# A change to a kernel

A Trainium2 kernel in raw Bass. Each change is traced through the code before it is run; then its result is given, and at the end why.

## The inputs

From the reference program:

~~~python
kernel_name = 'mk_seq_postln_d1_jaxref_r8_f9eae1'
_drawn_inputs = setup_inputs
def setup_inputs(seed: int=0):
    np.random.seed(seed)
    _w = jnp.asarray
    def _L0_attn_setup():
        import jax, jax.numpy as jnp
        import numpy as np
        import math
        B, S, HID = (2, 500, 128)
        H, W, STRIDE = (16, 64, 32)
        D = HID // H
        key = jax.random.key(seed)
        ks = jax.random.split(key, 10)
        std = 0.02
        inp = {'hidden_states': jax.random.normal(ks[0], (B, S, HID), dtype=jnp.float32), 'Wq': jax.random.normal(ks[1], (HID, HID), dtype=jnp.float32) * std, 'bq': jnp.zeros((HID,), dtype=jnp.float32), 'Wk': jax.random.normal(ks[2], (HID, HID), dtype=jnp.float32) * std, 'bk': jnp.zeros((HID,), dtype=jnp.float32), 'Wv': jax.random.normal(ks[3], (HID, HID), dtype=jnp.float32) * std, 'bv': jnp.zeros((HID,), dtype=jnp.float32), 'Wo': jax.random.normal(ks[4], (HID, HID), dtype=jnp.float32) * std, 'bo': jnp.zeros((HID,), dtype=jnp.float32), 'pos_bias': jax.random.normal(ks[5], (H, W, W), dtype=jnp.float32) * std}
        return inp
    _L0_attn_in = _L0_attn_setup()
    def _L0_ffn_setup():
        import jax, jax.numpy as jnp
        import numpy as np
        TOP_K = 2
        key = jax.random.key(seed)
        k0, k1, k2, k3, k4 = jax.random.split(key, 5)
        B, S, D, H, E = (4, 256, 128, 256, 8)
        x = jax.random.normal(k0, (B, S, D), dtype=jnp.float32)
        router_w = jax.random.normal(k1, (E, D), dtype=jnp.float32) * D ** (-0.5)
        w_gate = jax.random.normal(k2, (E, D, H), dtype=jnp.float32) * D ** (-0.5)
        w_up = jax.random.normal(k3, (E, D, H), dtype=jnp.float32) * D ** (-0.5)
        w_down = jax.random.normal(k4, (E, H, D), dtype=jnp.float32) * H ** (-0.5)
        return {'x': x, 'router_w': router_w, 'w_gate': w_gate, 'w_up': w_up, 'w_down': w_down}
    _L0_ffn_in = _L0_ffn_setup()
    _d = {'L0_attn_hidden_states': _L0_attn_in['hidden_states'], 'L0_attn_Wq': _L0_attn_in['Wq'], 'L0_attn_bq': _L0_attn_in['bq'], 'L0_attn_Wk': _L0_attn_in['Wk'], 'L0_attn_bk': _L0_attn_in['bk'], 'L0_attn_Wv': _L0_attn_in['Wv'], 'L0_attn_bv': _L0_attn_in['bv'], 'L0_attn_Wo': _L0_attn_in['Wo'], 'L0_attn_bo': _L0_attn_in['bo'], 'L0_attn_pos_bias': _L0_attn_in['pos_bias'], 'L0_ffn_router_w': _L0_ffn_in['router_w'], 'L0_ffn_w_gate': _L0_ffn_in['w_gate'], 'L0_ffn_w_up': _L0_ffn_in['w_up'], 'L0_ffn_w_down': _L0_ffn_in['w_down']}
    _x0 = _d['L0_attn_hidden_states']
    _d['L0_attn_hidden_states'] = jax.random.normal(jax.random.fold_in(jax.random.key(seed), 1), (32, 256, 128), dtype=_x0.dtype)
    del _x0
    return _d
def setup_inputs(seed=0):
    import zlib
    import numpy as np
    out = dict(_drawn_inputs(seed))
    spreads = {'L0_attn_bq': (0.0, 0.8),
     'L0_attn_bk': (0.0, 2.0),
     'L0_attn_bv': (0.0, 0.1),
     'L0_attn_bo': (0.0, 0.1)}
    factors = {'L0_attn_Wq': 7.716, 'L0_attn_Wk': 7.525, 'L0_attn_pos_bias': 26.638}
    for name, (base, spread) in spreads.items():
        noise = np.random.default_rng([zlib.crc32(name.encode()), seed]).standard_normal(out[name].shape)
        drawn = base * np.exp(spread * noise) if base else spread * noise
        out[name] = jnp.asarray(drawn.astype(out[name].dtype))
    for name, factor in factors.items():
        out[name] = (out[name] * factor).astype(out[name].dtype)
    return out
~~~

## The kernel

This version passes the check below. Parts that the changes do not touch are left out, as marked.

~~~python
from contextlib import ExitStack
import math
import concourse.bass as bass
from concourse import mybir
F32 = mybir.dt.float32
F32R = mybir.dt.float32r
F16 = mybir.dt.float16
BF16 = mybir.dt.bfloat16
U32 = mybir.dt.uint32
I32 = mybir.dt.int32
ALU = mybir.AluOpType
ACT = mybir.ActivationFunctionType
AX_X = mybir.AxisListType.X
P = 128
B, S, DM = 32, 256, 128
H, W, STRIDE = 16, 64, 32
D = DM // H
E, HID = 8, 256
# ... lines 19 to 21 left out
SCALE = 1.0 / float(D) ** 0.5
STEPS = B // 2
TOK = 2 * S
# ... lines 25 to 46 left out
G = 4
C = 4
BY_POOL = (3, 5, 7, 9, 11, 13)
ROUNDS = [(0,), (1,)] + [(n, n + 1) for n in range(2, CHUNKS - 2, 2)] + [(CHUNKS - 2,), (CHUNKS - 1,)]
DEEP = 8
def round_of(k):
    return [n for n, ks in enumerate(ROUNDS) if k in ks][0]
UNITS = [(0, 64), (128, 192), (256, 320), (384, 448), (32, 96), (160, 416), (288, 352)]
NU = len(UNITS)
# ... lines 56 to 62 left out
def build(nc, x, wq, bq, wk, bk, wv, bv, wo, bo, bias, bias_t, rw_t, wg, wu, wd, out):
    scratch = nc.dram_tensor("scratch", (2, 2, 4, C, D * G, TOK), F16, kind="Internal").ap()
# ... lines 65 to 69 left out
    with ExitStack() as ctx:
        def sb(name, shape, dt=F32):
            return ctx.enter_context(nc.sbuf_tensor(name, shape, dt))
        def sem(name):
            return ctx.enter_context(nc.semaphore(name))
# ... lines 75 to 91 left out
        b_q, b_k, b_v, b_qs = (sb(n, [P, 1]) for n in ("b_q", "b_k", "b_v", "b_qs"))
        b_o = sb("b_o", [P, P])
        bias_hl = sb("bias_hl", [P, 2, 1024], F16)
        wgu_sb = sb("wgu_sb", [P, E, 2, 2 * HID])
        wd_sb = sb("wd_sb", [P, E, 2, P])
# ... lines 97 to 104 left out
        def sb(name, shape, dt=F32):
            return attention.enter_context(nc.sbuf_tensor(name, shape, dt))
# ... lines 107 to 109 left out
        qk_f = sb("qk_f", [P, 2, TOK])
        qk_hl = sb("qk_hl", [P, 2, 2, TOK], F16)
        v_sb = sb("v_sb", [P, 2, NU, H, 2, D + 1])
        neg_max = sb("neg_max", [P, 2, 2, NU, H // 2])
        maxt_sb = sb("maxt_sb", [NU * H, P], BF16)
        max_rows = sb("max_rows", [P, NU * H // 2, 64], BF16)
        prob = sb("prob", [P, 2, 1024])
# ... lines 117 to 141 left out
        def reuse(tile, taken_up, *shape):
            n = math.prod(shape)
            part = tile[:, taken_up[0]:taken_up[0] + n]
            taken_up[0] += n
            return part.rearrange("p (a b) -> p a b", b=shape[1]) if len(shape) == 2 else part
        products_in = ExitStack()
        blocks = products_in.enter_context(nc.sbuf_tensor("blocks", [P, 2, 2, G, 4, TOK], F16))
        stack = products_in.enter_context(nc.sbuf_tensor("stack", [P, 2, 2, G, TOK], F16))
        final_y = blocks[:, :, :, :, :, :].rearrange("p m n g j t -> p (m n g j t)").bitcast(F32).rearrange(
            "p (n t c d) -> p n t c d", t=TT, c=TOP, d=DM)
        products_in.close()
        w_slot = sb("w_slot", [P, WBUF, 2, 2 * HID], F32R)
# ... lines 154 to 161 left out
        qk_free = qk_f[:, :, :].rearrange("p n t -> p (n t)")
        hl_free = qk_hl[:, :, :, :].rearrange("p n h t -> p (n h t)").bitcast(F32)
# ... lines 164 to 176 left out
        qk_in, bqk_in, consts_in = sem("qk_in"), sem("bqk_in"), sem("consts_in")
        ident_made, v_cleared = sem("ident_made"), sem("v_cleared")
        bias_in = sem("bias_in")
# ... lines 180 to 187 left out
        qk_ps, qk_copied = sem("qk_ps"), sem("qk_copied")
        v_ps, v_copied = sem("v_ps"), sem("v_copied")
        halves = sem("halves")
# ... lines 191 to 195 left out
        cleared = sem("cleared")
        rows_cleared = sem("rows_cleared")
        s_ready, max_done = sem("s_ready"), sem("max_done")
        maxt_ps, maxt_ready, rows_in = sem("maxt_ps"), sem("maxt_ready"), sem("rows_in")
        st_ready, exp_done, pv_done = sem("st_ready"), sem("exp_done"), sem("pv_done")
# ... lines 201 to 205 left out
        w_in, rw_in = sem("w_in"), sem("rw_in")
# ... lines 207 to 219 left out
        N_QK, N_CONST = 2, 4
        LINKS = 16
        def after(eng, semaphore, count):
            if not isinstance(count, int) or count > 0:
                eng.wait_ge(semaphore, count)
        def settle(eng):
            eng.nop(nofuse=True)
        def there(k):
            return not isinstance(k, int) or k < STEPS
        def all_steps(eng, step):
            for i in range(STEPS):
                step(i, i % 2, i == 0, i == STEPS - 1)
        def scratch_free(eng, k):
            after(eng, s_stacked, 80 * (k - 1))
            settle(eng)
            after(eng, t_stacked, 80 * (k - 1))
            settle(eng)
        def store_half(eng, k, par, n, copies=range(C)):
            eng.wait_ge(halves, 4 * k + 2 * n + 2)
            eng.nop(nofuse=True)
            for c in copies:
                part = c % 2 if n == 0 else c // 2
                eng.dma_start(scratch[par, n, :, c, :, :].rearrange("j r t -> r j t"),
                              qk_hl[:, n, part, :]).then_inc(scratched, 16)
# ... lines 244 to 249 stand in the diff
            nc.gpsimd.wait_ge(rows_made, k + 1)
            settle(nc.gpsimd)
        def scatter(k, n):
            nc.gpsimd.indirect_dma_start(slots, bass.IndirectOffsetOnAxis(ap=slot_at[:, k % 2, n:n + 1], axis=0),
                                         rows_sb[:, k % 2, n // TT, n % TT, :], None).then_inc(scattered[k % 2], 16)
        def ranks_ps(k):
            return bank[1 if there(k + 2) else 0][:, HALF:2 * HALF]
        def residual_ps(k):
            if there(k + 1):
                return [(quarter_ps[:, :, 0:WIDE], 0, TT)]
            return [(bank[0][:, 0:3 * WIDE].rearrange("p (t c) -> p t c", c=WIDE), 0, 3),
                    (o_ps[:, HALF:HALF + WIDE].unsqueeze(1), 3, TT)]
        def table_value(eng, table, s, largest):
            return eng.value_load(table[0:1, s:s + 1], min_val=0, max_val=largest)
# ... lines 264 to 268 left out
        def sb(name, shape, dt=F32):
            return ctx.enter_context(nc.sbuf_tensor(name, shape, dt))
# ... lines 271 to 274 left out
        y_sb = sb("y_sb", [P, 4, TT, DM])
        with nc.Block() as block:
            @block.sync
            def _(sp):
                def load(k):
                    after(sp, xt_ps, k + 1 - XDEEP)
                    settle(sp)
                    after(sp, xb_ready, k + 1 - XDEEP)
                    settle(sp)
                    sp.dma_start(x_sb[:, k % XDEEP, :, :], x_steps[k]).then_inc(x_in[k % XDEEP], 16)
                load(0)
                for n, src in enumerate((wq, wk)):
                    sp.dma_start(qk_f[:, n, 0:P], src).then_inc(qk_in, 16)
# ... lines 288 to 302 stand in the diff
                    store_half(sp, k, par, 1)
                def landed(k):
                    sp.wait_ge(scratched, 16 * 2 * C * (k + 1))
                    settle(sp)
                def stacks(k, par, n, signal, js=range(4)):
# ... lines 308 to 314 stand in the diff
                    for j in js:
                        block_in(sp, par, n, j, signal)
                def stacks_s(k, par):
                    after(sp, s_ready, NU * (k - 1))
                    settle(sp)
                    stacks(k, par, 0, s_stacked)
                def stacks_t(k, par):
# ... lines 322 to 338 stand in the diff
                    if there(i + 1):
                        stacks_t(i + 1, 1 - par)
                    if there(i + 2):
                        halves_out(i + 2, par)
                    if there(i + 2):
# ... lines 344 to 351 stand in the diff
                stacks_t(0, 0)
                load(2)
# ... lines 354 to 362 stand in the diff
                    settle(sp)
                    for n in range(SPARE):
                        at = E * REGION + n * HALF
                        sp.dma_start(slots[at:at + HALF, :].rearrange("(p t) c -> p t c", p=P),
                                     fill[:, n, :, :]).then_inc(filled, 16)
                def expert_fills():
                    sp.wait_ge(fill_made, 3)
                    sp.wait_ge(tables_begun, 1)
                    settle(sp)
                    for e in range(E):
                        at = sp.value_load(fill_at[0:1, e:e + 1], min_val=REGION * e, max_val=REGION * e + N_TOK)
                        sp.dma_start(slots[bass.ds(at, HALF), :].rearrange("(p t) c -> p t c", p=P),
                                     fill[:, e, :, :]).then_inc(filled, 16)
# ... lines 376 to 381 left out
                sp.wait_ge(st_ready, NU * (STEPS - 1))
# ... lines 383 to 405 left out
            def _(pool):
# ... lines 407 to 417 left out
                    link(pool.affine_select(out=fold_f[:, :], in_=fold_f[:, :], compare_op=ALU.not_equal, fill=1.0,
                                            base=base, pattern=[[-1, P]], channel_multiplier=1))
                link(pool.tensor_copy(fold[:, :], fold_f[:, :]))
                windows = half[:, :].rearrange("p (a q) -> p a q", a=2)
                link(pool.memset(half[:, :], 0.0))
                link(pool.affine_select(out=windows, in_=windows, compare_op=ALU.not_equal, fill=1.0, base=0,
                                        pattern=[[-1, 2], [0, 64]], channel_multiplier=1))
                pool.affine_select(out=windows, in_=windows, compare_op=ALU.not_equal, fill=1.0, base=-64,
                                   pattern=[[-1, 2], [0, 64]], channel_multiplier=1).then_inc(first_constants, 1)
                pool.wait_ge(first_constants, 1)
                def add_bias(k, par):
                    pool.wait_ge(x_in[k % XDEEP], 16 * (k // XDEEP + 1))
                    after(pool, res_done, k - 1)
# ... lines 431 to 439 stand in the diff
                        pool.wait_ge(halves, 4 * k + 2 * n + 1)
                        pool.tensor_tensor(qk_hl[:, n, 1, :], qk_f[:, n, :], qk_hl[:, n, 0, :], ALU.subtract).then_inc(halves, 1)
                def deviation(k):
                    pool.wait_ge(mv_done, k + 1)
                    settle(pool)
                    pool.tensor_scalar(ve[:, :], mean_var[:, :, 1], EPS, None, ALU.add).then_inc(ve_done, 1)
                    pool.wait_ge(ve_done, k + 1)
                    after(pool, x1_done, k)
                    settle(pool)
                    pool.tensor_tensor(rstd[:, :], ve[:, :], minus_half[:, :], ALU.pow).then_inc(rstd_done, 1)
                def powers(k):
                    pool.wait_ge(neg_done, k + 1)
                    settle(pool)
                    pool.tensor_tensor(expo[:, :], euler[:, :], neg_top[:, :], ALU.pow).then_inc(expo_done, 1)
                def table_constants():
                    pool.wait_ge(halves, 4 * STEPS)
# ... lines 456 to 464 left out
                def make_fill():
                    pool.wait_ge(st_ready, NU * (STEPS - 1))
# ... lines 467 to 480 left out
                def step(i, par, first, last):
                    if i >= 3:
                        pool.wait_ge(st_ready, NU * i + 1)
                        settle(pool)
                        scatter(i - 3, NU)
                    if there(i + 2):
                        split(i + 2)
# ... lines 488 to 492 left out
                    if there(i + 1):
                        add_bias(i + 1, 1 - par)
# ... lines 495 to 511 left out
                        for n in range(TT, TOP * TT):
                            scatter(i - 2, n)
                        make_fill()
                        routed(i - 1)
                        for n in range(TOP * TT):
                            scatter(i - 1, n)
                    elif i >= 2:
                        for u in range(4, NU):
                            behind(i, u)
                            scatter(i - 2, u)
                link(pool.memset(v_sb[:, :, :, :, :, :], 0.0))
                for a in range(2):
                    for par in range(2):
# ... lines 525 to 533 stand in the diff
                               allow_small_or_imprecise_dtypes=True))
                link(pool.memset(ones[:, :], 1.0))
                link(pool.affine_select(out=tri[:, :], in_=ones[:, :], compare_op=ALU.is_gt, fill=0.0, base=0,
                                        pattern=[[1, P]], channel_multiplier=-1))
                for par in range(2):
# ... lines 539 to 544 stand in the diff
                for n, shares in enumerate(SHARES):
                    for q in range(4):
                        link(pool.tensor_scalar(diag[32 * q:32 * q + 32, q // 2, n, :], fold_f[32 * q:32 * q + 32, 0:64],
                                                shares[q % 2], None, ALU.mult))
                pool.memset(member[:, :, :], 0.0).then_inc(constants, 1)
                pool.wait_ge(constants, 1)
                all_steps(pool, step)
                for s in range(SLOT_CHUNKS):
                    results_out(s)
                    if s == 0:
                        deviation(STEPS - 1)
                    if s == 4:
                        powers(STEPS - 1)
# ... lines 558 to 567 left out
                def powers2(r, ks):
                    n, at = len(ks), slice(ks[0] % DEEP, ks[0] % DEEP + len(ks))
# ... lines 570 to 578 left out
                pool.wait_ge(halves_made, 1)
                for r, ks in enumerate(ROUNDS):
                    for k in ROUNDS[r + 1] if r + 1 < len(ROUNDS) else ():
                        if k in BY_POOL:
                            choices(k)
                    powers2(r, ks)
            @block.scalar
            def _(act):
                act.wait_ge(qk_in, 16 * N_QK)
                for n, w in enumerate((w_q, w_k)):
                    act.copy(w[:, :].rearrange("p (r j) -> p r j", j=4),
                             qk_f[:, n, 0:P].rearrange("p (j r) -> p r j", j=4)).then_inc(w_turned, 1)
                def xt_copy(k, par):
# ... lines 592 to 599 stand in the diff
                def values_of(par, units, quarter, a, src, tiles, rows=32):
                    dst = slice(32 * quarter, 32 * quarter + rows)
                    return act.copy(v_sb[dst, par, units, :, a, 0:D],
                                    quarter_ps[32 * src:32 * src + rows, tiles, 0:P].rearrange("p t (h d) -> p t h d", d=D))
                def v_copy(k, par, part):
                    if part == 0:
                        act.wait_ge(v_ps, k + 1)
                        after(act, pv_done, NU * (k - 1))
                        act.copy(x_logit[:, k % 2, :, :], quarter_ps[:, :, DM:WIDE])
                        for a in range(2):
                            values_of(par, slice(0, TT), 2 * a, a, 2 * a, slice(0, TT), 64)
                    elif part == 1:
                        for quarter in range(2):
                            values_of(par, slice(TT, NU), quarter, 0, quarter + 1, slice(0, 3))
                    else:
                        values_of(par, slice(4, 7, 2), 2, 1, 3, slice(0, 3, 2))
                        values_of(par, slice(4, 7, 2), 3, 1, 0, slice(1, 4, 2))
                        values_of(par, slice(5, 6), 2, 1, 1, slice(3, 4))
                        values_of(par, slice(5, 6), 3, 1, 2, slice(3, 4)).then_inc(v_copied, 1)
# ... lines 619 to 622 left out
                def norm(k, ts):
# ... lines 624 to 627 left out
                    for t in ts:
                        last = act.activation(rows_sb[:, k % 2, 0, t, 0:DM], res[:, t, :], ACT.Identity,
                                              bias=shift1[:, t:t + 1], scale=rstd[:, t:t + 1])
                    if ts[-1] == TT - 1:
                        last.then_inc(x1_done, 1)
                def ctx_copy(k):
                    act.wait_ge(ctx_done, NU * (k + 1))
                    after(act, wo_ps, k)
                    act.activation(ctxt_sb[:, :], ctx_ps[:, :], ACT.Identity, bias=b_v[:, :], scale=1.0).then_inc(ctxt_ready, 1)
                def step(i, par, first, last):
                    if not first:
                        ctx_copy(i - 1)
                    for u in range(NU):
                        act.wait_ge(st_ready, NU * i + u + 1)
                        after(act, pv_done, NU * i + u - 1)
                        act.activation(prob[:, (par + u) % 2, :], turned_scores(i, u)[:, :, :].rearrange("p b c -> p (b c)"),
                                       ACT.Exp).then_inc(exp_done, 1)
                        if u == 0 and first:
                            xt_copy(2, 0)
                        if u == (1 if first else 0) and there(i + 2):
                            qk_copy(i + 2)
                        if 2 <= u < 5 and there(i + 1):
                            v_copy(i + 1, 1 - par, u - 2)
# ... lines 651 to 658 left out
                    if there(i + 3):
                        xt_copy(i + 3, 1 - par)
                def weights_high(e):
                    if e == 0:
                        act.wait_ge(w_in, 48)
                    act.copy(wgu_sb[:, e, 0, :].bitcast(F32R), wgu_sb[:, e, 1, :]).then_inc(w_high, 1)
                def expert_of(s):
                    return table_value(act, expert_at, s, E - 1)
                def weights_in(s, e):
                    after(act, up_ps, s + 1 - WBUF)
                    settle(act)
                    act.copy(w_slot[:, s % WBUF, :, :], wgu_sb[:, e, :, :]).then_inc(w_ready, 1)
                def high(s):
                    act.wait_ge(xt2_ps, s + 1)
                    after(act, up_ps, s + 1 - HBUF)
                    settle(act)
                    act.copy(x_hi[:, s % HBUF, :], turned_ps(s)).then_inc(x_high, 1)
                def silu(s):
                    act.wait_ge(gate_ps, s + 1)
                    after(act, h_done, s - 1)
                    act.activation(silu_sb[:, s % 2, :], (score_ps, scoret_ps)[s % 2][:, 0, :], ACT.Silu).then_inc(silu_done, 1)
                xt_copy(0, 0)
                act.wait_ge(bqk_in, 32)
# ... lines 682 to 702 stand in the diff
                ctx_copy(STEPS - 1)
                high(1)
                weights_in(1, expert_of(1))
                for s in range(SLOT_CHUNKS):
                    if s + 2 < SLOT_CHUNKS:
                        if s + 2 == FIRST:
                            act.wait_ge(tables, 2)
                        e = expert_of(s + 2)
                    silu(s)
                    if s + 2 < SLOT_CHUNKS:
                        high(s + 2)
                        weights_in(s + 2, e)
                    if s in (5, 6):
                        norm(STEPS - 1, (0, 1) if s == 5 else (2, 3))
                for n in range(RBUF):
                    act.wait_ge(result_out[n], 16 * HT * len(range(n, SLOT_CHUNKS, RBUF)))
                    settle(act)
                for k in range(AHEAD):
                    act.dma_start(final_y[:, k, :, :, :].rearrange("p t c d -> p (t c d)"),
                                 results_steps[k]).then_inc(final_in[k], 16)
                for k in range(CHUNKS):
                    act.wait_ge(shift2_done, round_of(k) + 1)
                    after(act, y_out[k % 4], 16 * (k // 4))
                    for t in range(TT if k < CHUNKS - 1 else 2):
                        last = act.activation(y_sb[:, k % 4, t, :], total_sb[:, k % DEEP, t, :], ACT.Identity,
                                              bias=shift2[:, k % DEEP, t:t + 1], scale=rstd2[:, k % DEEP, t:t + 1])
# ... lines 729 to 744 stand in the diff
                dve.tensor_tensor(bias_hl[64:128, 1, :], prob[64:128, 1, :], bias_hl[64:128, 1, :],
                                  ALU.subtract).then_inc(dve_made, 1)
                dve.memset(ctxt_sb[:, 2 * P:3 * P], 1.0).then_inc(sums_made, 1)
                dve.wait_ge(sums_made, 1)
                dve.wait_ge(rw_in, 32)
# ... lines 750 to 756 stand in the diff
                                      AX_X, ALU.max, negate=True).then_inc(max_done, 1)
                def max_copy(k):
                    dve.wait_ge(maxt_ps, k + 1)
                    after(dve, rows_in, 32 * k)
                    dve.tensor_copy(maxt_sb[:, :], bank[0][0:NU * H, 0:P]).then_inc(maxt_ready, 1)
                def normalise(i, par, u):
                    n = NU * i + u
                    dve.wait_ge(pv_done, n + 1)
                    o = o_ps[:, 0:144].rearrange("p (h a d) -> p h a d", h=8, a=2)
                    dve.reciprocal(recip[:, :, :], o[:, :, :, D]).then_inc(recip_done, 1)
                    dve.wait_ge(recip_done, n + 1)
                    after(dve, ctx_done, n - 1)
                    dve.tensor_tensor(o_sb[:, (par + u) % 2, :, :, :].rearrange("p a h d -> p h a d"), o[:, :, :, 0:D],
# ... lines 770 to 802 left out
                def top_a(k):
# ... lines 804 to 810 left out
                    link(dve.tensor_tensor(logit[:, :, :], sum_logit[:, :, :], mean_logit[:, :, :], ALU.subtract), k, 2)
# ... lines 812 to 906 left out
                def weights_low(e):
                    dve.wait_ge(w_high, e + 1)
                    settle(dve)
                    dve.tensor_tensor(wgu_sb[:, e, 1, :], wgu_sb[:, e, 1, :], wgu_sb[:, e, 0, :],
                                      ALU.subtract).then_inc(w_low, 1)
# ... lines 912 to 916 left out
                def count_known(par):
# ... lines 918 to 921 left out
                    tied(dve.tensor_tensor(taken, counts[:, par, :], region, ALU.subtract))
# ... lines 923 to 937 left out
                def count_rest(par):
                    dve.tensor_copy(fill_at[:, :], counts[:, par, :]).then_inc(tables_begun, 1)
                    tied(dve.scalar_tensor_tensor(out=taken, in0=counts[:, par, :], scalar=float(HALF - 1), in1=region,
                                                  op0=ALU.add, op1=ALU.subtract))
# ... lines 942 to 947 left out
                def count_done():
                    tied(dve.tensor_tensor(ahead, full, cum, ALU.subtract))
# ... lines 950 to 952 left out
                def count_left():
                    tied(dve.tensor_reduce(rem, over, AX_X, ALU.add))
                    tied(dve.tensor_tensor(rem, rem, first_of[:, 0:E], ALU.subtract))
                    tied(dve.tensor_tensor(rise, first_of[:, 0:E], first_of[:, 1:E + 1], ALU.subtract))
# ... lines 957 to 982 left out
                def low(s):
# ... lines 984 to 986 left out
                    dve.tensor_tensor(x_lo[:, s % HBUF, :], turned_ps(s), x_hi[:, s % HBUF, :].bitcast(F32),
                                      ALU.subtract).then_inc(x_low, 1)
# ... lines 989 to 992 left out
                    dve.tensor_tensor(h_sb[:, s % HBUF, :, :].rearrange("p c t -> p (c t)"), silu_sb[:, s % 2, :],
                                      (score_ps, scoret_ps)[s % 2][:, 1, :], ALU.mult).then_inc(h_done, 1)
                def scale(s):
                    dve.wait_ge(y_ps, s + 1)
                    after(dve, result_out[s % RBUF], 16 * HT * (s // RBUF))
                    settle(dve)
                    y = (o_ps, ctx_ps)[s % 2]
                    dve.tensor_copy(result_at[s % RBUF][:, :], xin[:, s % XBUF, :, DM + 1])
                    for t in range(HT):
                        last = dve.scalar_tensor_tensor(out=scaled_sb[:, s % RBUF, t, :], in0=y[:, t * P:(t + 1) * P],
                                                        scalar=xin[:, s % XBUF, t, DM:DM + 1], in1=xin[:, s % XBUF, t, 0:DM],
                                                        op0=ALU.mult, op1=ALU.add)
                    last.then_inc(scaled, 1)
# ... lines 1006 to 1011 stand in the diff
                for s in range(SLOT_CHUNKS):
                    if s >= LATE:
                        scale(s - LATE)
                    hidden(s)
                    if s + 2 < SLOT_CHUNKS:
                        low(s + 2)
                    if s == 0:
                        residual(STEPS - 1, 1)
                        deviations(STEPS - 1)
                    if s == 4:
                        shift_x1(STEPS - 1)
                    if s == 8:
                        second_rows(STEPS - 1)
# ... lines 1025 to 1058 left out
                def shift(r, ks):
                    at = slice(ks[0] % DEEP, ks[0] % DEEP + len(ks))
# ... lines 1061 to 1067 left out
                for r, ks in enumerate(ROUNDS):
# ... lines 1069 to 1090 left out
                for t in range(2, TT):
                    last = dve.tensor_scalar(y_sb[:, k % 4, t, :], total_sb[:, k % DEEP, t, :], mv2[:, k % DEEP, t, 0:1],
                                             rstd2[:, k % DEEP, t:t + 1], ALU.subtract, ALU.mult)
                last.then_inc(last_rows, 1)
            @block.tensor
            def _(pe):
                pe.wait_ge(ident_made, 1)
                def turn_x(k, par):
                    pe.wait_ge(x_in[k % XDEEP], 16 * (k // XDEEP + 1))
                    if k == 1:
                        pe.wait_ge(qk_copied, 2)
                    elif k >= 2:
# ... lines 1103 to 1107 left out
                def project_qk(k, par):
                    after(pe, maxt_ready, k - 1)
                    pe.wait_ge(xt_ready, k + 1)
                    if k == 1:
                        pe.wait_ge(qk_copied, 2)
                    for n, w in enumerate((w_q, w_k)):
# ... lines 1114 to 1116 left out
                def router_products():
                    pe.wait_ge(rw_in, 32)
                    pe.wait_ge(wo_turned, 1)
                    pe.wait_ge(sums_made, 2)
                    for n, part in enumerate((0, 2, 1)):
                        last = pe.matmul(o_ps[:, n * E:(n + 1) * E], ctxt_sb[:, part * P:(part + 1) * P], w_v[:, DM:WIDE],
# ... lines 1123 to 1136 left out
                def project_v(k, par):
                    if k >= 2:
                        pe.wait_ge(res_done, k - 1)
                    else:
                        pe.wait_ge(qk_copied, 2 * (k + 2))
# ... lines 1142 to 1145 left out
                def products(ps, par, u, a_of, b_of):
                    for g in range(G):
                        for n in range(2):
                            k = slice(64 * n, 64 * n + 64)
                            for a in range(2):
                                t0 = UNITS[u][a]
                                last = pe.matmul(ps[64 * a:64 * a + 64, n, 2 * g * W:2 * (g + 1) * W],
                                                 stack[k, par, a_of, g, t0:t0 + W],
                                                 blocks[k, par, b_of, g, 2 * n:2 * n + 2, t0:t0 + W],
# ... lines 1155 to 1163 left out
                def bias_t(i, u):
# ... lines 1165 to 1172 left out
                def scores_t(i, par, u):
                    if u == 0:
                        pe.wait_ge(t_stacked, 80 * (i + 1))
                        pe.wait_ge(rows_in, 32 * (i + 1))
                    for n in range(2):
                        for a in range(2):
                            rows = slice(64 * a, 64 * a + 64)
                            pe.matmul(turned_scores(i, u)[rows, n, :], half[64 * n:64 * n + 64, rows],
                                      max_rows[64 * n:64 * n + 64, 8 * u:8 * u + 8, :].rearrange("p h q -> p (h q)"),
                                      start=False, stop=False, skip_group_check=True)
                    products(turned_scores(i, u), par, u, 1, 0).then_inc(st_ready, 1)
                def values(i, par, u):
# ... lines 1185 to 1189 left out
                    if u < 3:
                        for pair in range(H // 2):
                            cols = slice(18 * pair, 18 * pair + 18)
                            for quarter in range(4):
                                rows = slice(32 * quarter, 32 * quarter + 32)
                                h, q0 = 2 * pair + quarter // 2, 32 * (quarter % 2)
                                last = pe.matmul(o_ps[rows, cols], prob[:, (par + u) % 2, h * W + q0:h * W + q0 + 32],
                                                 v_sb[:, par, u, h, :, :].rearrange("p a d -> p (a d)"), start=True, stop=True)
                    else:
                        for h in range(H):
                            rows = slice(64 * (h % 2), 64 * (h % 2) + 64)
                            cols = slice(18 * (h // 2), 18 * (h // 2) + 18)
                            last = pe.matmul(o_ps[rows, cols], prob[:, (par + u) % 2, h * W:(h + 1) * W],
                                             v_sb[:, par, u, h, :, :].rearrange("p a d -> p (a d)"), start=True, stop=True)
                    last.then_inc(pv_done, 1)
                def context(i, par, u):
# ... lines 1206 to 1209 left out
                    for a in range(2):
                        t0 = UNITS[u][a]
                        for e in range(2):
                            rows = slice(64 * e, 64 * e + 64)
                            last = pe.matmul(ctx_ps[rows, t0:t0 + W],
# ... lines 1215 to 1218 left out
                def project_out(k):
                    pe.wait_ge(ctxt_ready, k + 1)
                    if there(k + 1):
                        pe.wait_ge(maxt_ready, k + 2)
                    after(pe, chain, LINKS * (k - 1) + 13)
                    if there(k + 3):
                        pe.wait_ge(qk_copied, 2 * (k + 4))
# ... lines 1226 to 1236 left out
                def step(i, par, first, last):
                    for u in range(TURNS):
                        if u < NU:
                            if u or first:
                                bias_t(i, u)
# ... lines 1242 to 1249 left out
                        if u == 0:
                            if first:
                                turn_x(2, 0)
                            elif last:
                                project_out(i - 1)
                            elif there(i + 2):
# ... lines 1256 to 1260 left out
                        if u == NU + 1:
                            if there(i + 1):
                                bias_t(i + 1, 0)
# ... lines 1264 to 1283 left out
                def turn(s):
# ... lines 1285 to 1289 left out
                    elif s == 2 * HT * HBUF:
# ... lines 1291 to 1296 left out
                def gate_up(s):
# ... lines 1298 to 1301 left out
                    for n, signal in ((0, gate_ps), (1, up_ps)):
                        for hh in range(2):
                            cols = slice(n * HID + hh * P, n * HID + hh * P + P)
# ... lines 1305 to 1309 left out
                def down(s, e):
                    pe.wait_ge(h_done, s + 1)
                    after(pe, scaled, s - 1)
                    if s == 0:
                        pe.wait_ge(res_done, STEPS)
                    y = (o_ps, ctx_ps)[s % 2]
                    for t in range(HT):
                        cols = slice(t * P, (t + 1) * P)
                        for c in range(2):
                            last = pe.matmul(y[:, cols], h_sb[:, s % HBUF, c, cols], wd_sb[:, e, c, :],
                                             start=(c == 0), stop=(c == 1))
                    last.then_inc(y_ps, 1)
                for k in range(2):
                    turn_x(k, k)
# ... lines 1324 to 1330 stand in the diff
                for v in range(NU):
                    bias_s(0, v, (score_ps, scoret_ps)[v % 2], 1)
                    scores(0, 0, v, (score_ps, scoret_ps)[v % 2])
                turn_maxima(0, 0)
                router_products()
                all_steps(pe, step)
                turn(1)
                pe.wait_ge(tables, 1)
                e_of = None
                for s in range(SLOT_CHUNKS):
                    if s == FIRST:
                        pe.wait_ge(tables, 2)
                    e_before, e_of = e_of, table_value(pe, expert_at, s, E - 1)
# ... lines 1344 to 1353 left out
def kernel(**inputs):
# ... lines 1355 to 1359 left out
    qk = np.array([8 * (4 * g + j) + d for j in range(4) for d in range(D) for g in range(G)])
    order = np.empty(H, int)
    for j in range(4):
        for g in range(G):
# ... lines 1364 to 1366 left out
    bias = a["pos_bias"][order]
    arrays = {
        "x": a["hidden_states"], "wq": a["Wq"][:, qk], "bq": a["bq"][qk], "wk": a["Wk"][:, qk], "bk": a["bk"][qk],
        "wv": a["Wv"][:, vals], "bv": a["bv"][turned], "wo": a["Wo"][turned], "bo": a["bo"],
        "bias": bias.transpose(1, 0, 2).reshape(W, H * W), "bias_t": bias.transpose(2, 0, 1).reshape(W, H * W),
        "rw_t": a["router_w"].T, "wg": a["w_gate"], "wu": a["w_up"], "wd": a["w_down"],
# ... lines 1373 to 1383 left out
~~~

## The check

Each version is built for the chip and then run in the instruction-level simulator with its race detector on. The run must end, and the outputs must be finite and agree with the reference within bounds. A version can fail by a data race, a semaphore race, a deadlock, NaN or inf, wrong values, a read of memory that it has not written, or a refusal by the build. The simulator fills memory that was never written with NaN and refuses most reads of bytes that still belong to an earlier tile.

## Change 1, to the kernel above

~~~diff
--- before.py
+++ after.py
@@ -244,6 +244,13 @@
         def block_in(eng, par, n, j, signal):
             eng.dma_start(blocks[32 * j:32 * j + 32, par, 1 - n, :, j, :],
                           scratch[par, 1 - n, j].rearrange("c (d g) t -> (c d) g t", g=G)).then_inc(signal, 16)
+        def maxima_in(eng, k):
+            after(eng, st_ready, NU * k)
+            settle(eng)
+            eng.wait_ge(maxt_ready, k + 1)
+            settle(eng)
+            for a in range(2):
+                eng.dma_start(max_rows[a:a + 65:64, :, :], maxt_sb[:, 64 * a:64 * a + 64]).then_inc(rows_in, 16)
         def routed(k):
             nc.gpsimd.wait_ge(chain, LINKS * (k + 1))
             settle(nc.gpsimd)
@@ -288,15 +295,16 @@
                 for dst, src in ((b_q, bq), (b_k, bk)):
                     sp.dma_start(dst[:, :], src.rearrange("(j r a) -> r j a", j=4, a=1),
                                  allow_slow_non_contiguous=True).then_inc(bqk_in, 16)
+                load(1)
+                for n, src in ((0, bias), (1, bias_t)):
+                    for rows in (0, 64):
+                        sp.dma_start(prob[rows:rows + 64, n, :], src).then_inc(bias_in, 16)
                 for dst, src in ((w_v, wv), (w_o, wo)):
                     sp.dma_start(dst[:, 0:DM], src).then_inc(consts_in, 16)
                 sp.dma_start(b_v[:, :], bv.rearrange("(p a) -> p a", a=1)).then_inc(consts_in, 16)
                 sp.dma_start(b_o[:, :], bo.rearrange("(a d) -> a d", a=1).to_broadcast([P, DM])).then_inc(consts_in, 16)
                 sp.dma_start(w_v[:, DM:WIDE], rw_t).then_inc(rw_in, 16)
                 sp.dma_start(b_oc[:, :], bo.rearrange("(p a) -> p a", a=1)).then_inc(rw_in, 16)
-                for n, src in ((0, bias), (1, bias_t)):
-                    for rows in (0, 64):
-                        sp.dma_start(prob[rows:rows + 64, n, :], src).then_inc(bias_in, 16)
                 def halves_out(k, par):
                     scratch_free(sp, k)
                     store_half(sp, k, par, 0)
@@ -308,7 +316,7 @@
                     after(sp, signal, 80 * k)
                     settle(sp)
                     if isinstance(k, int) and k < 2:
-                        sp.wait_ge(cleared, k + 1)
+                        sp.wait_ge(cleared, 2 * k + n + 1)
                         settle(sp)
                     sp.dma_start(stack[:, par, n, :, :],
                                  scratch[par, n].rearrange("j c (d g) t -> (j c d) g t", g=G)).then_inc(signal, 16)
@@ -322,17 +330,13 @@
                     after(sp, st_ready, NU * (k - 1))
                     settle(sp)
                     stacks(k, par, 1, t_stacked)
-                def weights():
-                    sp.dma_start(wgu_sb[:, :, 1, 0:HID], wg.rearrange("e d h -> d e h")).then_inc(w_in, 16)
-                    sp.dma_start(wgu_sb[:, :, 1, HID:2 * HID], wu.rearrange("e d h -> d e h")).then_inc(w_in, 16)
-                    sp.dma_start(wd_sb[:, :, :, :], wd.rearrange("e (n p) d -> p e n d", p=P)).then_inc(w_in, 16)
-                def rows(k):
-                    after(sp, st_ready, NU * k)
-                    settle(sp)
-                    sp.wait_ge(maxt_ready, k + 1)
-                    settle(sp)
-                    for a in range(2):
-                        sp.dma_start(max_rows[a:a + 65:64, :, :], maxt_sb[:, 64 * a:64 * a + 64]).then_inc(rows_in, 16)
+                def weights(n):
+                    if n == 0:
+                        sp.dma_start(wgu_sb[:, :, 1, 0:HID], wg.rearrange("e d h -> d e h")).then_inc(w_in, 16)
+                    elif n == 1:
+                        sp.dma_start(wgu_sb[:, :, 1, HID:2 * HID], wu.rearrange("e d h -> d e h")).then_inc(w_in, 16)
+                    else:
+                        sp.dma_start(wd_sb[:, :, :, :], wd.rearrange("e (n p) d -> p e n d", p=P)).then_inc(w_in, 16)
                 def step(i, par, first, last):
                     if there(i + 3):
                         load(i + 3)
@@ -344,8 +348,9 @@
                         landed(i + 2)
                         stacks_s(i + 2, par)
                     if there(i + 1):
-                        rows(i + 1)
-                load(1)
+                        maxima_in(sp, i + 1)
+                    if 1 <= i < 4:
+                        weights(i - 1)
                 store_half(sp, 0, 0, 0)
                 landed(0)
                 stacks(0, 0, 0, s_stacked, range(2))
@@ -354,9 +359,6 @@
                 store_half(sp, 1, 1, 0)
                 landed(1)
                 stacks_s(1, 1)
-                sp.wait_ge(rows_cleared, 1)
-                rows(0)
-                weights()
                 all_steps(sp, step)
                 def spare_fills():
                     sp.wait_ge(fill_made, 2)
@@ -431,9 +433,9 @@
                     settle(pool)
                     pool.tensor_tensor(xb_sb[:, par, :, :], x_sb[:, k % XDEEP, :, :],
                                        b_o[:, :].unsqueeze(1).to_broadcast([P, TT, P]), ALU.add).then_inc(xb_ready, 1)
-                def split(k, ns=range(2)):
+                def split(k):
                     after(pool, scratched, 16 * 2 * C * k)
-                    for n in ns:
+                    for n in range(2):
                         pool.wait_ge(qk_copied, 2 * k + n + 1)
                         settle(pool)
                         pool.tensor_copy(qk_hl[:, n, 0, :], qk_f[:, n, :]).then_inc(halves, 1)
@@ -525,9 +527,7 @@
                         link(pool.memset(v_sb[64 * a:64 * a + 64, par, :, :, a, D:D + 1], 1.0))
                 pool.memset(euler[:, :], EULER).then_inc(v_cleared, 1)
                 pool.wait_ge(v_cleared, 1)
-                split(0, (0,))
-                pool.wait_ge(consts_in, 16 * N_CONST)
-                add_bias(0, 0)
+                pool.wait_ge(halves, 4)
                 link(pool.iota(lane[:, :], pattern=[[1, E]], base=0, channel_multiplier=0,
                                allow_small_or_imprecise_dtypes=True))
                 link(pool.iota(counts[:, 1, :], pattern=[[REGION, E]], base=0, channel_multiplier=0,
@@ -539,6 +539,8 @@
                     for c in range(TOP):
                         link(pool.iota(rows_sb[:, par, c, :, DM + 1], pattern=[[TOP * P, TT]], base=TOP * TOK * par + c,
                                        channel_multiplier=TOP, allow_small_or_imprecise_dtypes=True))
+                pool.wait_ge(consts_in, 16 * N_CONST)
+                add_bias(0, 0)
                 split(1)
                 pool.memset(max_rows[:, :, :], 0.0).then_inc(rows_cleared, 1)
                 link(pool.memset(diag[:, :, :, :], 0.0))
@@ -592,8 +594,9 @@
                     act.wait_ge(xt_ps, k + 1)
                     after(act, v_ps, k - 1)
                     act.copy(xt_sb[:, par, :], bank[1][:, :]).then_inc(xt_ready, 1)
-                def qk_copy(k):
-                    for n, (b, s) in enumerate(((b_qs, SCALE), (b_k, 1.0))):
+                def qk_copy(k, ns=range(2)):
+                    for n in ns:
+                        b, s = ((b_qs, SCALE), (b_k, 1.0))[n]
                         act.wait_ge(qk_ps, 2 * k + n + 1)
                         after(act, halves, 4 * k - 2 + 2 * n)
                         act.activation(qk_f[:, n, :], bank[n][:, :], ACT.Identity, bias=b[:, :], scale=s).then_inc(qk_copied, 1)
@@ -682,21 +685,25 @@
                 act.mul(b_qs[:, :], b_q[:, :], SCALE).then_inc(bqs_ready, 1)
                 act.wait_ge(bqs_ready, 1)
                 qk_copy(0)
+                xt_copy(1, 1)
                 store_half(act, 0, 0, 1)
-                xt_copy(1, 1)
+                qk_copy(1, (0,))
                 act.wait_ge(cleared, 1)
                 act.wait_ge(scratched, 16 * 2 * C)
                 act.nop(nofuse=True)
                 for j in range(2, 4):
                     block_in(act, 0, 0, j, s_stacked)
-                qk_copy(1)
+                qk_copy(1, (1,))
                 act.wait_ge(consts_in, 16 * N_CONST)
                 act.wait_ge(v_cleared, 1)
-                for part in range(3):
+                v_copy(0, 0, 0)
+                store_half(act, 1, 1, 1)
+                for part in range(1, 3):
                     v_copy(0, 0, part)
-                store_half(act, 1, 1, 1)
                 act.wait_ge(wo_ps1, 1)
                 act.copy(ctxt_sb[:, 0:P], o_ps[:, HALF:HALF + P]).then_inc(wo_turned, 1)
+                act.wait_ge(rows_cleared, 1)
+                maxima_in(act, 0)
                 router_sums()
                 all_steps(act, step)
                 high(0)
@@ -729,16 +736,19 @@
                     last.then_inc(y_done, 1)
             @block.vector
             def _(dve):
-                def clear(par):
-                    dve.memset(blocks[:, par, :, :, :, :].rearrange("p n g j t -> p (n g j t)").bitcast(F32),
-                               0.0).then_inc(cleared, 1)
-                clear(0)
-                dve.wait_ge(qk_copied, 2)
-                dve.wait_ge(halves, 2)
-                settle(dve)
-                dve.tensor_copy(qk_hl[:, 1, 0, :], qk_f[:, 1, :]).then_inc(halves, 1)
-                dve.wait_ge(halves, 3)
-                dve.tensor_tensor(qk_hl[:, 1, 1, :], qk_f[:, 1, :], qk_hl[:, 1, 0, :], ALU.subtract).then_inc(halves, 1)
+                def clear(par, n, groups=slice(0, G)):
+                    return dve.memset(blocks[:, par, n, groups, :, :].rearrange("p g j t -> p (g j t)").bitcast(F32), 0.0)
+                def split_first(n):
+                    dve.wait_ge(qk_copied, n + 1)
+                    settle(dve)
+                    dve.tensor_copy(qk_hl[:, n, 0, :], qk_f[:, n, :]).then_inc(halves, 1)
+                    dve.wait_ge(halves, 2 * n + 1)
+                    dve.tensor_tensor(qk_hl[:, n, 1, :], qk_f[:, n, :], qk_hl[:, n, 0, :], ALU.subtract).then_inc(halves, 1)
+                clear(0, 1).then_inc(cleared, 1)
+                clear(0, 0, slice(0, G // 2))
+                split_first(0)
+                split_first(1)
+                clear(0, 0, slice(G // 2, G)).then_inc(cleared, 1)
                 dve.wait_ge(bias_in, 64)
                 dve.tensor_copy(bias_hl[:, :, :], prob[:, :, :]).then_inc(dve_made, 1)
                 dve.wait_ge(dve_made, 1)
@@ -750,7 +760,7 @@
                 settle(dve)
                 dve.tensor_scalar(ctxt_sb[:, P:2 * P], ctxt_sb[:, 2 * P:3 * P], b_oc[:, 0:1], None,
                                   ALU.mult).then_inc(sums_made, 1)
-                clear(1)
+                clear(1, 1).then_inc(cleared, 1)
                 def maximum(k, par, v, ps=score_ps):
                     dve.wait_ge(s_ready, NU * k + v + 1)
                     dve.tensor_reduce(neg_max[:, par, :, v, :], ps[:, :, :].rearrange("p b (h k) -> p b h k", k=W),
@@ -1006,6 +1016,7 @@
                 for v in range(NU):
                     maximum(0, 0, v, (score_ps, scoret_ps)[v % 2])
                 max_copy(0)
+                clear(1, 0).then_inc(cleared, 1)
                 all_steps(dve, step)
                 low(0)
                 low(1)
@@ -1324,7 +1335,7 @@
                     project_qk(k, k)
                 pe.wait_ge(first_constants, 1)
                 pe.wait_ge(consts_in, 16 * N_CONST)
-                pe.wait_ge(rw_in, 16)
+                pe.wait_ge(rw_in, 32)
                 project_v(0, 0)
                 pe.transpose(o_ps[:, HALF:HALF + P], w_o[:, 0:DM], ident[:, :]).then_inc(wo_ps1, 1)
                 pe.wait_ge(dve_made, 2)
~~~

### Trace

1. Hunks in order.
 - `maxima_in(eng, k)`: takes over `rows(k)` with an engine argument; max_rows, maxt_sb, rows_in.
 - SP prologue: `load(1)` and the four bias loads into prob move ahead of the constants; x_in, bias_in.
 - `stacks`: waits `cleared >= 2*k + n + 1` instead of `k + 1`.
 - `weights(n)`: one DMA per call, in steps 1, 2, 3; w_in. SP's prologue `rows(0)`, `weights()` and `rows_cleared` wait go.
 - Pool: `split` loses `ns`; `split(0, (0,))` becomes a wait `halves >= 4`; `add_bias(0, 0)` moves after the iotas.
 - ACT: `qk_copy` gains `ns`; xt_copy(1), the halves of qk_copy(1) and store_half(1) are reordered; it issues `maxima_in(act, 0)`.
 - DVE: `clear` is cut by n and groups; `split_first` does both halves of step 0; `clear(1, 0)` follows max_copy(0).
 - PE: rw_in 16 becomes 32.

2. cleared. DVE's increments in order are clear(0,1)=1, the second part of clear(0,0)=2, clear(1,1)=3, clear(1,0)=4. `block_in` writes `blocks[..., par, 1 - n, ...]`.
 - k=0, n=0 writes blocks[0,1] and waits 1. ACT's j=2,3 also wait `cleared, 1`.
 - k=0, n=1 writes blocks[0,0] and waits 2.
 - k=1, n=0 writes blocks[1,1] and waits 3.
 - k=1, n=1 writes blocks[1,0] and waits 4.
 All four index the plane that was zeroed.

3. Does count 2 also cover groups 0 and 1, whose memset carries no increment? The second memset follows on the same queue, and the Trainium skill's PSUM page calls the VectorE queue strict FIFO. More firmly, split_first lies between them with waits of its own, and the last memset completes after it. `slice(0, 2)` and `slice(2, 4)` cover G=4. Each view is 2*4*512 fp16 contiguous, an even count, so `bitcast(F32)` gives 2048 words.

4. halves for step 0. split_first(0) waits qk_copied 1, copies (halves 1), waits `2*0+1 = 1`, subtracts (2). split_first(1) waits qk_copied 2, copies (3), waits 3, subtracts (4). The subtract's read of `qk_hl[:, n, 0, :]` is therefore behind a semaphore. SP's store_half(0,0,0) needs 2 and ACT's store_half(0,0,1) needs 4; both match the half they read.

5. Can Pool's increments get mixed into DVE's? Pool waits `halves, 4` first, so split(1) starts from 4: it waits scratched 128, qk_copied 3, copies (5), waits `4*1+0+1 = 5`, subtracts (6), and then 7 and 8. Its overwriting of qk_hl needs all eight step-0 stores: 4 from SP and 4 from ACT, 8*16 = 128. SP's step-1 store waits halves 6, so no step-1 store can fill that 128 early.

6. qk_f reuse. `qk_copy(1, (0,))` waits qk_ps 3 and halves `4-2 = 2`: the n=0 subtract has read qk_f. `qk_copy(1, (1,))` waits qk_ps 4 and halves 4. The middle trip, qk_copy(2) with both n, waits halves 6 and 8, the split(1) values. Inside `for n in ns` the tuple is indexed by n, so n=1 alone takes b_k and 1.0.

7. Is there a cycle in ACT's prologue? qk_copy(0), then xt_copy(1,1) needs turn_x(1): x_in of load(1), issued early, and qk_copied 2, just given. load(1) waits xt_ps and xb_ready at `2 - XDEEP`; XDEEP is not printed, but for any depth of 2 or more both waits drop out. store_half(0) needs halves 4, from DVE after qk_copied 2. qk_copy(1,(0,)) needs project_qk(1), which has xt_ready 2 and qk_copied 2. The scratched 128 wait needs SP's store (halves 2) and ACT's own, already issued. qk_copy(1,(1,)) gives qk_copied 4, which frees project_v(0). v_copy part 0 needs v_ps 1 from it.

8. store_half(act,1,1,1) now stands between v_copy parts 0 and 1 and waits halves 8. Pool's road to 8 is halves 4, iotas, consts_in 64, add_bias(0), scratched 128, qk_copied 3 and 4; none needs v_copy parts 1 or 2. It closes without a cycle. v_copied still follows the last value copy. PE's lines that wait on it before reusing quarter_ps are left out; since the increment still follows every read, a wait there covers the delayed parts too.

9. maxima_in(act, 0). ACT waits rows_cleared 1, which Pool gives after split(1), and maxt_ready 1. The latter needs PE's scores and turn_maxima(0,0): s_stacked 80 (SP 16+32, ACT 32, all issued earlier), dve_made 2, and the seven maxima on DVE. wo_turned, which router_products wants after turn_maxima, is given before maxima_in. `router_sums` comes after, and nothing before maxt_ready needs it.

10. Two queues now write max_rows and raise rows_in. Could SP's k=1 run beside ACT's k=0? SP waits st_ready 7; each st_ready comes from scores_t(0), whose u=0 waits `rows_in, 32`, the full count of ACT's two DMAs. Bytes and counts are both ordered. max_copy(1) waits rows_in 32 before overwriting maxt_sb. PE sees the zeroed rows because ACT waited rows_cleared ahead of the DMA.

11. SP at the end of its prologue and after: landed(1) needs scratched 256, hence ACT's store at halves 8. stacks_s(1,1) needs cleared 3, placed after DVE's sums_made wait, fed by its own memset, and its rw_in wait, fed by early DMAs. stacks_t(1) in step 0 needs cleared 4, after max_copy(0), which waits maxt_ps 1 and rows_in 0. PE's first scores need only step-0 stacks. No loop back to SP's step 0 appears.

12. Constants. bias_in is still 64 from four loads. rw_in totals 32, so PE's 32 can be met, and b_oc no longer counts towards a wait for w_v. add_bias(0) still follows consts_in 64 before reading b_o; its later xb_ready is awaited only by loads and later readers.

13. weights. Three DMAs of 16 still total 48, and weights_high(0) waits 48. wgu_sb and wd_sb come from the outer context, not attention memory, so no earlier tile shares them. weights(2) is issued at the end of SP's step 3, behind st_ready 28. Would ACT ask for weights before that and block? The caller of weights_high is in the left-out lines. A call before step 3 would hang; no printed line shows one.

14. Legality: memset, fp16 copy and mixed subtract on DVE use operands in SBUF, starting at one partition; ACT already issues DMAs through store_half and block_in. The partition step of 64 is on dim 0 of max_rows.

15. Forecast. No fault was found on the printed lines. The riskiest new access is the max_rows write from two queues, closed by `pe.wait_ge(rows_in, 32 * (i + 1))` ahead of the st_ready that SP awaits. The remaining doubt is the unseen call of weights_high against the delayed loads, which would be a hang. A pass is expected.

Verdict before the run: it passes the check (chance of passing: 85 in 100).

### Result

The version passed the check. It also gave the right result on a Trainium2 chip.

## Why change 1 passed

A near version failed with a semaphore race:

~~~text
SemaphoreRace: PE (I-10213) waits for semaphore $161 rw_in >= 16, which can be met by SP (I-70) (incremented it to 16) and also by SP (I-71) (incremented it to 32): on hardware the wait may pass after either.
~~~

From that version to this one:

~~~diff
--- before.py
+++ after.py
@@ -1336,5 +1336,5 @@
                 pe.wait_ge(first_constants, 1)
                 pe.wait_ge(consts_in, 16 * N_CONST)
-                pe.wait_ge(rw_in, 16)
+                pe.wait_ge(rw_in, 32)
                 project_v(0, 0)
                 pe.transpose(o_ps[:, HALF:HALF + P], w_o[:, 0:DM], ident[:, :]).then_inc(wo_ps1, 1)
~~~

The easiest place to break is the first wait on `rw_in`. Two DMAs raise it: the load of `w_v[:, DM:WIDE]` from `rw_t`, then the load of `b_oc`, each `.then_inc(rw_in, 16)`. The Trainium skill's DMA page says that a DMA's participating engines finish independently, that two DMAs in flight sharing one semaphore can fill each other's count, and that completion is not FIFO per issuing engine. So a count of 16 does not show that the `rw_t` load has landed; only 32 shows both.

PE's `pe.wait_ge(rw_in, 32)` before `project_v(0, 0)` asks for that full count. The near version differs only in `pe.wait_ge(rw_in, 16)`, and its message says that the wait can be met by SP (I-70), to 16, and also by SP (I-71), to 32. By program order these are likely the `rw_t` and `b_oc` loads.

The earlier kernel also waited for 16 and passed. One difference in order is printed: `load(1)`, which PE's `turn_x(1, 1)` awaits before this wait, then stood behind both `rw_in` loads on SP's queue, and this change moves it ahead of them. That place in the queue does not by itself show that the two loads had landed. What exactly protected it is not shown by a run.

The `cleared` counts 1 to 4, the `halves` counts and the `rows_in` handover to ACT hold by the printed waits.

The trace in hindsight. The forecast was right. Step 12 decided it, but thinly: "rw_in totals 32, so PE's 32 can be met, and b_oc no longer counts towards a wait for w_v." The total is right, 2 × 16; the reason is misworded, since `b_oc` still increments `rw_in` and 32 needs both loads. The step never says that 16 was ambiguous. Step 15 ranked the `max_rows` handover as riskiest, while the near version's fault was `rw_in`. Steps 2 to 6 and 10 recount correctly. Steps 7, 8 and 13 left XDEEP, a v_copied wait and the call of `weights_high` open on left-out lines; the pass settles the feared hang in the simulator, and the chip run gave the right result.

To carry over. When a change moves DMA loads or the waits near them, list every DMA that increments each semaphore and check, for a wait for less than their total that the engine's earlier waits do not already show met, that each increment it does not count is ordered after the wait or after the increments that it counts.
